# Metaformer block: linear attention, then routed expert layers over sixteen images

A Trainium2 kernel in raw Bass, and a series of changes to it. Each change is traced through the code, then its result is given.

Each engine runs its own queue, and semaphores alone order the queues. `rounds` drives sixteen steps, one per image: four written out, a `Fori` of two trips of four, and four written out again, with later stages of earlier images folded into each step through the flags `c`, `f` and `d`. The tensor queue writes transposes and products into PSUM areas such as `p_k`, `p_g`, `p_e` and `p_chan`. The scalar queue copies or exponentiates them out, the vector queue forms low halves, residual sums and statistics, and the Pool queue scales and normalises. The sync queue loads images into a ring of four `x_in` buffers and two `x_res` buffers, and stores the attention result for the expert layers that follow.

## The inputs

The reference program's inputs, by name, type and shape:

~~~text
x: float32 [16, 128, 32, 32]
L0_conv_w_qkv: float32 [768, 128]
L0_conv_w_out: float32 [128, 256]
L0_conv_b_out: float32 [128]
L0_ffn_Wr: float32 [128, 8]
L0_ffn_br: float32 [8]
L0_ffn_W1: float32 [8, 128, 128]
L0_ffn_b1: float32 [8, 128]
L0_ffn_g1: float32 [8, 128]
L0_ffn_be1: float32 [8, 128]
L0_ffn_m1: float32 [8, 128]
L0_ffn_v1: float32 [8, 128]
L0_ffn_W2: float32 [8, 128, 128]
L0_ffn_b2: float32 [8, 128]
L0_ffn_g2: float32 [8, 128]
L0_ffn_be2: float32 [8, 128]
L0_ffn_m2: float32 [8, 128]
L0_ffn_v2: float32 [8, 128]
L0_ffn_Wo: float32 [8, 128, 128]
L0_ffn_bo: float32 [8, 128]
~~~

## The kernel

This version passes the check below. Parts that the changes do not touch are left out, as marked.

~~~python
from contextlib import ExitStack
import numpy as np
import concourse.bass as bass
from concourse import mybir
F32 = mybir.dt.float32
F32R = mybir.dt.float32r
ALU = mybir.AluOpType
ACT = mybir.ActivationFunctionType
AX = mybir.AxisListType
IMAGES, C, SIDE = 16, 128, 32
PIXELS = SIDE * SIDE
CHUNKS = PIXELS // 128
HEADS, HEAD_DIM = 8, 32
LATENT = HEADS * HEAD_DIM
EXPERTS, HIDDEN = 8, 128
BANK = 512
LN_C_EPS, LN_T_EPS, BN_EPS = 1e-6, 1e-5, 1e-3
G1, V1, B1, M1, BE1, G2, V2, B2, M2, BE2 = range(10)
S1, T1, S2 = range(3)
MINUS_HALF, BN_EPS_K, ONE_C, MINUS_ONE = range(4)
CONSTANTS = {MINUS_HALF: -0.5, BN_EPS_K: BN_EPS, ONE_C: 1.0 / C, MINUS_ONE: -1.0}
TWO_MEAN, DIFFERENCE, SQUARES, BETWEEN, MINUS_MEAN, WITHIN, VARIANCE = range(7)
SHIFT, RSTD = range(2)
OF_X, OF_X1 = slice(0, 1), slice(1, 2)
def wait(engine, semaphore, count):
    if not isinstance(count, int) or count > 0:
        engine.wait_ge(semaphore, count)
def at(t, n):
    return isinstance(t, int) and t == n
def metaformer_kernel(nc, x, w_qkv, w_out, b_out, Wr, br, W1, W2, Wo, small, bo, ident_in, heads_in, out):
    SLOTS = IMAGES * EXPERTS
    L3_LAG = 4
    RING = 4
    SPREAD = 3
    BRIDGED = 6
    EARLY = 4
    LAST_PIECES = [slice(0, BANK), slice(BANK, BANK + 256), slice(BANK + 256, PIXELS)]
    MIDDLE = 6
    CONSTANTS_SET = 8 + len(CONSTANTS)
    x1_dram = nc.dram_tensor("x1_scratch", [IMAGES, C, PIXELS], F32, kind="Internal").ap()
    rows_dram = nc.dram_tensor("rows_scratch", [IMAGES + 4, 1, 3 * PIXELS], F32, kind="Internal").ap()
    route_dram = nc.dram_tensor("route_scratch", [EXPERTS, PIXELS], F32, kind="Internal").ap()
    with ExitStack() as ctx:
        def sb(name, shape, dt=F32):
            return ctx.enter_context(nc.sbuf_tensor(name, shape, dt))
        def sem(name):
            return ctx.enter_context(nc.semaphore(name))
        psum = ctx.enter_context(nc.psum_tensor("psum", [128, 8, BANK], F32))
        def banks(first, n):
            return psum[:, first:first + n, :].rearrange("p b n -> p (b n)")
# ... lines 51 to 62 left out
        def as_tokens(n):
            return route_all[:, n].rearrange("p (n c) -> p n c", n=CHUNKS)
# ... lines 65 to 71 left out
        small_sb = sb("small_sb", [HIDDEN, 10, EXPERTS])
        bn_std = sb("bn_std", [HIDDEN, 2, EXPERTS])
        bn_tmp = sb("bn_tmp", [HIDDEN, 2, EXPERTS])
        cols = sb("cols", [HIDDEN, 3, EXPERTS])
        minus_mean = sb("minus_mean", [128, 128])
        xT = sb("xT", [128, CHUNKS, C])
        x1T = sb("x1T", [128, CHUNKS, C])
        ln_wait = sb("ln_wait", [128, CHUNKS])
        const = sb("const", [128, len(CONSTANTS), 2 * CHUNKS])
        eps = sb("eps", [128, 2, CHUNKS])
        w_mean = sb("w_mean", [128, 6])
        x_res = [sb(f"x_res{p}", [C, PIXELS]) for p in range(2)]
        sb("spacer", [128, 56])
        xn_hi = [sb(f"xn_hi{p}", [C, PIXELS], F32R) for p in range(2)]
        xn_lo = [sb(f"xn_lo{p}", [C, PIXELS], F32R) for p in range(2)]
        ek = [route_all[:, j] for j in (0, 1)]
        ekT = route_all[:, 2:4].rearrange("p e (n d) -> p (e n) d", d=LATENT)
        negmax = sb("negmax", [128, 2])
        rawmax = sb("rawmax", [128, 2, 2])
        sums = [sb(f"sums{p}", [128, 2]) for p in range(2)]
        rsum = sb("rsum", [128, 2])
        gT = sb("gT", [C, LATENT])
        y_sb = sb("y_sb", [128, 2, C])
        mT_hi = sb("mT_hi", [C, C], F32R)
        mT_lo = sb("mT_lo", [C, C], F32R)
# ... lines 97 to 138 left out
        norm2_middle = sem("norm2_middle")
        norm2_last, feat_done = sem("norm2_last"), sem("feat_done")
        def rounds(engine, step):
            def valid(t):
                return dict(s=t + 3 < IMAGES, n=t + 2 < IMAGES, a=t + 1 < IMAGES, c=t >= 1, f=t >= 2, d=t >= 3)
            for t in range(4):
                step(t, t, **valid(t))
            with engine.Fori(0, 2) as i:
                for t in range(4, 8):
                    step(4 * i + t, t % 4, **valid(t))
            for t in range(IMAGES - 4, IMAGES):
                step(t, t % 4, **valid(t))
        SHARED = IMAGES - 5
        def norm2_split(image):
            return 4 if isinstance(image, int) and image >= SHARED else 0
        def in_count(u, r):
            return 4 * u - 4 * r + 16
        def stored_count(index, q):
            return 8 * index - 8 * q + 16
        featT = xT[:].rearrange("p n c -> p (n c)")
        logits = sb("logits", [128, CHUNKS, EXPERTS])
        top = sb("top", [128, CHUNKS])
        shifted = sb("shifted", [128, CHUNKS, EXPERTS])
        grown = sb("grown", [128, CHUNKS, EXPERTS])
        total = sb("total", [128, CHUNKS])
        share = sb("share", [128, CHUNKS])
        route = sb("route", [128, EXPERTS, CHUNKS])
        routeT = sb("routeT", [EXPERTS, PIXELS])
        route_rows = heads[0:EXPERTS * CHUNKS, :]
        bias_out = x1T[:].rearrange("p n c -> p (n c)")
        sb("spacer_experts", [128, 104])
        xs_in = [sb(f"xs_in{p}", [C, PIXELS]) for p in range(2)]
        xs_hi = [sb(f"xs_hi{p}", [C, PIXELS], F32R) for p in range(2)]
        xs_lo = [sb(f"xs_lo{p}", [C, PIXELS], F32R) for p in range(2)]
        h1_hi = [sb(f"h1_hi{p}", [HIDDEN, PIXELS], F32R) for p in range(2)]
        h1_lo = [sb(f"h1_lo{p}", [HIDDEN, PIXELS], F32R) for p in range(2)]
        z2_early = [sb(f"z2_early{p}", [HIDDEN, PIXELS])[:] for p in range(2)] + [
            t[:].rearrange("p n c -> p (n c)") for t in (feat, xn2T)]
        feat_most = sb("feat_most", [C, PIXELS])
        h2w = [w_raw[:, p].rearrange("p e h -> p (e h)") for p in range(3)] + [feat_most[:]]
        h2_hi = [sb(f"h2_hi{p}", [HIDDEN, PIXELS], F32R) for p in range(2)] + xn_hi
        h2_lo = [sb(f"h2_lo{p}", [HIDDEN, PIXELS], F32R) for p in range(2)] + xn_lo
        x_in = [route_all[:, 6], route_all[:, 7], z2_early[0], z2_early[1]]
        x_tokens = [xT[:], as_tokens(4), xs_in[1][:].rearrange("p (n c) -> p n c", c=C), as_tokens(5)]
        x1_tokens = [x1T[:], w_raw[:, 2]]
        def rstd_rows(t):
            return xs_in[0][:] if isinstance(t, int) and t < 4 else w_raw[:, 0].rearrange("p e h -> p (e h)")
# ... lines 186 to 215 left out
        def exists(s):
            return not isinstance(s, int) or 0 <= s < SLOTS
        block = ctx.enter_context(nc.Block())
        @block.sync
        def _(sp):
            sp.dma_start(ident[:], ident_in).then_inc(ident_loaded, 16)
            sp.dma_start(x_in[0][:, 0:BANK], x[0][:, 0:BANK]).then_inc(x0_loaded, 16)
            sp.dma_start(x_in[0][:, BANK:PIXELS], x[0][:, BANK:PIXELS]).then_inc(in_loaded[0], 16)
            sp.dma_start(small_sb[:], small).then_inc(small_loaded, 16)
            sp.dma_start(wqkv_sb[:], w_qkv.rearrange("(t p) c -> p t c", p=128)).then_inc(attn_w, 16)
            sp.dma_start(wout_sb[:], w_out).then_inc(attn_w, 16)
            sp.dma_start(heads[:], heads_in).then_inc(attn_w, 16)
            sp.dma_start(bout_sb[:], b_out).then_inc(attn_w, 16)
            sp.dma_start(x_in[1], x[1]).then_inc(in_loaded[1], 16)
            sp.dma_start(bo_sb[:], bo).then_inc(expert_w, 16)
            sp.dma_start(wr_sb[:], Wr).then_inc(expert_w, 16)
            sp.dma_start(br_sb[:], br).then_inc(expert_w, 16)
            for k, w in enumerate((W1, W2, Wo)):
                sp.dma_start(w_raw[:, k], w.rearrange("e c h -> c e h")).then_inc(expert_w, 16)
            for u in (2, 3):
                sp.dma_start(x_in[u], x[u]).then_inc(in_loaded[u], 16)
            def load_rows(b):
                sp.wait_ge(xs_made, b)
                sp.dma_start(rows[:].rearrange("p (k c) -> p k c", k=2),
                             rows_dram[b + 4].rearrange("o (k c) -> o k c", k=3)[:, 0:3:2, :].to_broadcast([128, 2, PIXELS])
                             ).then_inc(rows_loaded, 16)
            def store_rows(index, q):
                sp.wait_ge(rows_moved, index + 1)
                sp.dma_start(rows_dram[index].rearrange("o (r c) -> (o r) c", c=128), rows_out[q][:]).then_inc(rows_stored[q], 16)
            def step(t, r, s, n, a, c, f, d):
                p = r % 2
                q = 1 - p
                store_rows(t, p)
                if a:
                    sp.wait_ge(rows_stored[p], stored_count(t, p))
                    wait(sp, x_scaled, t)
                    if at(t, 0):
                        sp.wait_ge(by_head_done, 2)
                    if not isinstance(t, int):
                        sp.wait_ge(w_split, 2)
                    sp.dma_start(rstd_rows(t), rows_dram[t, 0:1, PIXELS:2 * PIXELS].to_broadcast([128, PIXELS])).then_inc(r_loaded, 16)
                if not isinstance(t, int) or t >= 2:
                    sp.wait_ge(x1_stored[p], 8 * t - 8 * p)
                if not isinstance(t, int) or t + 4 < IMAGES:
                    sp.wait_ge(xn_lo_done, t + 1)
                    sp.dma_start(x_in[r], x[t + 4]).then_inc(in_loaded[r], 16)
                if at(t, IMAGES - 3):
                    sp.wait_ge(rows_stored[0], stored_count(4, 0))
                    sp.wait_ge(x1_stored[0], 16)
                    sp.wait_ge(by_head_done, 2)
                    load_rows(0)
                    sp.dma_start(xs_in[0][:], x1_dram[0]).then_inc(xs_loaded[0], 16)
                if at(t, IMAGES - 1):
                    sp.wait_ge(rows_stored[1], stored_count(5, 1))
                    sp.wait_ge(x1_stored[1], 16)
                    sp.wait_ge(g_done, IMAGES - 1)
                    sp.dma_start(xs_in[1][:], x1_dram[1]).then_inc(xs_loaded[1], 16)
                if not isinstance(t, int) or t >= 2:
                    sp.wait_ge(x1t_done, t - 1)
                sp.dma_start(x_res[p][:], x[t]).then_inc(res_loaded[p], 16)
                if c:
                    sp.wait_ge(x1_done, t)
                    sp.dma_start(x1_dram[t - 1], x_res[q][:]).then_inc(x1_stored[q], 16)
                if at(t, IMAGES - 2):
                    load_rows(1)
            rounds(sp, step)
            for index in range(IMAGES, IMAGES + 4):
                store_rows(index, index % 2)
                if index == IMAGES + 1:
                    sp.wait_ge(x1_done, IMAGES)
                    sp.dma_start(x1_dram[IMAGES - 1], x_res[1][:]).then_inc(x1_stored[1], 16)
            sp.wait_ge(routeT_moved, 1)
            sp.dma_start(route_dram.rearrange("e (n p) -> (e n) p", p=128), route_rows).then_inc(route_stored, 16)
# ... lines 289 to 292 left out
            for p in range(2):
                sp.wait_ge(x1_stored[p], 16 * (IMAGES // 2))
                sp.wait_ge(rows_stored[p], 16 * (IMAGES // 2 + 2))
                sp.wait_ge(x1t_done, IMAGES)
                sp.dma_start(x_res[p][:], x1_dram[p]).then_inc(x1_loaded[p], 16)
            def load(b, p):
                sp.wait_ge(xs_lo_done, b - 1)
# ... lines 300 to 302 left out
                sp.wait_ge(out_done, b - 1)
                sp.dma_start(out[b - 2], x_res[p][:]).then_inc(out_stored[p], 16)
                sp.wait_ge(out_stored[p], 8 * b - 8 * p)
                sp.dma_start(x_res[p][:], x1_dram[b]).then_inc(x1_loaded[p], 16)
            with sp.Fori(0, IMAGES // 2 - 1) as i:
                for p in range(2):
                    load(2 * i + (2 + p), p)
            sp.wait_ge(out_done, IMAGES - 1)
            sp.dma_start(out[IMAGES - 2], x_res[0][:]).then_inc(out_stored[0], 16)
            sp.wait_ge(out_stored[0], 16 * (IMAGES // 2))
            for n, px in enumerate(LAST_PIECES):
                sp.wait_ge(last_done, n + 1)
                sp.dma_start(out[IMAGES - 1][:, px], x_res[1][:, px]).then_inc(out_stored[n % 2], 16)
            sp.wait_ge(out_stored[0], 16 * (IMAGES // 2 + 2))
            sp.wait_ge(out_stored[1], 16 * (IMAGES // 2))
        @block.tensor
        def _(pe):
            def step(t, r, s, n, a, c, f, d):
                p = r % 2
                q = 1 - p
                k_half(t, p, 0)
                k_half(t, p, 1)
                if at(t, 0):
                    product_by_head(1)
                    pe.wait_ge(wout_spread, 2)
                    pe.wait_ge(wk_moved, 1)
                    pe.wait_ge(first_cols_done, 1)
                    spread_scales(p_chan, S1)
                    pe.wait_ge(by_head_moved, 1)
                    turn_rows(-1, 3, p_e)
                    turn_x(2, 2, 1)
                if at(t, 1):
                    pe.wait_ge(w1_shifted, 1)
                    pe.wait_ge(cols_done, 1)
                    spread_scales(p_chan, S2)
                if c:
                    pe.wait_ge(g_moved, t)
                    heads_out()
                if f:
                    pe.wait_ge(x1_done, t - 1)
                    turn(p_chan, lambda n: x_res[p][:, 128 * n:128 * (n + 1)]).then_inc(x1t_done, 1)
                if s and not at(t, 0):
                    turn_x(t + 3, (r + 3) % 4, 2 * t + 1)
                if at(t, IMAGES - 1):
                    pe.wait_ge(exp_done, 2 * t + 1)
                    pe.wait_ge(xs_lo_done, 1)
                    half_layer1(p_k, 0, 0)
                if c:
                    pe.wait_ge(y_moved, t)
                    for j in range(2):
                        mm = pe.matmul(p_g[:, 256:384], wqkv_sb[:, j, :], y_sb[:, j, :], start=j == 0, stop=j == 1)
                    mm.then_inc(m_done, 1)
                turn_e(t, 0)
                turn_e(t, 1)
                if at(t, IMAGES - 1):
                    half_layer1(p_k, 0, 1).then_inc(l1_done, 1)
                if c:
                    pe.wait_ge(m_lo_done, t)
                    wait(pe, copy2_done, t - 1)
                    add_m(q)
                turn_e(t, 2)
                if at(t, 0):
                    pe.wait_ge(expert_w, 6 * 16)
                    shifts_through_wo()
                add_g(t, r, 0)
                turn_e(t, 3)
                if at(t, 0):
                    shift_weights()
                    turn_x(3, 3, 1)
                for i in range(1, 4):
                    add_g(t, r, i)
                turn_rows(t, r, p_e)
            def turn_x(u, k, exponentials):
                pe.wait_ge(in_loaded[k], in_count(u, k))
                pe.wait_ge(exp_done, exponentials)
                pe.wait_ge(copy1_done, u)
                turn(p_k, lambda n: x_in[k][:, 128 * n:128 * (n + 1)]).then_inc(tx_done, 1)
            def product_by_head(j):
                pe.wait_ge(w_centred, 1)
                pe.wait_ge(wout_spread, j + 1)
                pe.matmul((p_e, p_g)[j], wqkv_sb[:, 4 + j, :], wout_by_head[:, j].rearrange("p h c -> p (h c)"),
                          start=True, stop=True).then_inc(by_head_done, 1)
            def heads_out():
                for j in range(2):
                    for h in range(4):
                        mm = pe.matmul(p_g[32 * h:32 * (h + 1), 128 * j:128 * (j + 1)],
                                       gT[:, 128 * j + 32 * h:128 * j + 32 * (h + 1)],
                                       by_head[:, j, 128 * h:128 * (h + 1)], start=True, stop=True)
                mm.then_inc(y_done, 1)
            def add_m(q):
                for n in range(2):
                    px = slice(BANK * n, BANK * (n + 1))
                    pe.matmul(p_chan[:, px], mT_hi[:], xn_hi[q][:, px], start=True, stop=False)
                    pe.matmul(p_chan[:, px], mT_hi[:], xn_lo[q][:, px], start=False, stop=False)
                    mm = pe.matmul(p_chan[:, px], mT_lo[:], xn_hi[q][:, px], start=False, stop=True)
                mm.then_inc(mx_done, 1)
            def turn_rows(t, k, bank):
                pe.wait_ge(ln_done, t + 3)
                wait(pe, rows_moved, t + 1)
                if bank is p_e and not at(t, -1):
                    pe.wait_ge(e_moved, 4 * t + 4)
                pe.transpose(bank[0:3 * CHUNKS, 384:512],
                             norms[:, k].rearrange("p f k n -> p (f k n)")[:, CHUNKS:4 * CHUNKS], ident[:]).then_inc(rows_turned, 1)
            def keep_running(count):
                for _ in range(count):
                    pe.matmul(p_late[:, 0:128], minus_mean[:], minus_mean[:], start=True, stop=True)
# ... lines 409 to 412 left out
            def shift_weights():
                pe.wait_ge(scaled, 1)
                for e in range(EXPERTS):
                    pe.matmul(p_chan[:, 128 * e:128 * (e + 1)], minus_mean[:], w_raw[:, 0, e, :], start=True, stop=False)
                    mm = pe.matmul(p_chan[:, 128 * e:128 * (e + 1)], cols[:, T1, e:e + 1].to_broadcast([128, 128]), ident[:],
                                   start=False, stop=True)
                mm.then_inc(shift_done, 1)
            def shifts_through_wo():
# ... lines 421 to 425 left out
                mm.then_inc(wo_t2_done, 1)
            def turn(dst, chunk):
                return turn_part(dst, 128, chunk)
            def turn_part(dst, rows, chunk, first=0, last=CHUNKS):
                for n in range(first, last):
                    mm = pe.transpose(dst[0:rows, 128 * n:128 * (n + 1)], chunk(n), ident[:])
                return mm
            def k_half(t, p, j):
                half = slice(128 * j, 128 * (j + 1))
                if j == 0:
                    if at(t, 0):
                        pe.wait_ge(xn0_lo_done, 1)
                        pe.wait_ge(copy1_done, 2)
                        pe.wait_ge(wk_moved, 1)
                    else:
                        pe.wait_ge(xn_lo_done, t + 1)
                        pe.wait_ge(copy1_done, min(t + 3, IMAGES) if isinstance(t, int) else t + 3)
                for n in range(2):
                    px = slice(BANK * n, BANK * (n + 1))
                    if at(t, 0) and (j, n) == (0, 1):
                        pe.wait_ge(xn_lo_done, 1)
                    for w, xs in ((wkT_hi, xn_hi), (wkT_lo, xn_hi), (wkT_hi, xn_lo)):
                        mm = pe.matmul(k_out[j][:, px], w[:, half], xs[p][:, px],
                                       start=w is wkT_hi and xs is xn_hi, stop=xs is xn_lo)
                    mm.then_inc(k_done, 1)
            def turn_e(t, i):
                if i == 0:
                    pe.wait_ge(exp_done, 2 * t + 2)
                    pe.wait_ge(rows_moved, t + 1)
                if i == 3:
                    pe.wait_ge(e_moved, 4 * t + 1)
# ... lines 457 to 461 left out
                mm.then_inc(e_done, 1)
            def add_g(t, r, i):
                pe.wait_ge(e_moved, 4 * t + i + 1)
                if at(t, 0) and i == 0:
                    pe.wait_ge(bo_full_done, 1)
                for n in range(2):
                    chunk = 2 * i + n
                    mm = pe.matmul(p_g[:, 0:LATENT], x_tokens[r][:, chunk, :], ekT[:, chunk, :],
                                   start=chunk == 0, stop=chunk == CHUNKS - 1)
                if i == 3:
                    mm.then_inc(g_done, 1)
            def layer(dst, which, e, hi, lo, first, last):
# ... lines 474 to 478 left out
                return mm
            def half_layer1(dst, s, n):
                px = slice(BANK * n, BANK * (n + 1))
                for w, part in ((w_hi, xs_hi[0]), (w_lo, xs_hi[0]), (w_hi, xs_lo[0])):
                    mm = pe.matmul(dst[:, px], w[:, 0, s, :], part[:, px], start=w is w_hi and part is xs_hi[0],
                                   stop=part is xs_lo[0], skip_group_check=True)
                return mm
            def half_layer2(n):
                px = slice(BANK * n, BANK * (n + 1))
                for w, part in ((w_hi, h1_hi[0]), (w_lo, h1_hi[0]), (w_hi, h1_lo[0])):
                    mm = pe.matmul(z2[:, px], w[:, 1, 0, :], part[:, px], start=w is w_hi and part is h1_hi[0],
                                   stop=part is h1_lo[0], skip_group_check=True)
                return mm
            def layer1_into(dst, s):
                layer(dst, 0, s, xs_hi[0], xs_lo[0], True, True).then_inc(l1_done, 1)
            def layer1(s, k, image):
                e, p = k % EXPERTS, k // EXPERTS
                if e == 0:
                    pe.wait_ge(xs_lo_done, image + 1)
                wait(pe, h1_lo_done, s - 1)
                layer(z1[k % 2], 0, e, xs_hi[p], xs_lo[p], True, True).then_inc(l1_done, 1)
            def layer2(s, k):
                pe.wait_ge(h1_lo_done, s + 1)
                if isinstance(s, int) and s <= EARLY:
                    wait(pe, z2_moved, s)
                elif at(s, EARLY + 1):
                    pe.wait_ge(h2w_done, EARLY)
                elif not at(s, SLOTS - 1):
                    pe.wait_ge(h2w_done, s)
                layer(z1[(k + 1) % 2] if at(s, SLOTS - 1) else z2, 1, k % EXPERTS, h1_hi[k % 2], h1_lo[k % 2],
                      True, True).then_inc(l2_done, 1)
# ... lines 510 to 530 left out
            pe.wait_ge(x0_loaded, 16)
            turn_part(p_k, 128, lambda n: x_in[0][:, 128 * n:128 * (n + 1)], 0, 4).then_inc(x0_turned, 1)
            pe.wait_ge(in_loaded[0], 16)
            turn_part(p_k, 128, lambda n: x_in[0][:, 128 * n:128 * (n + 1)], 4, CHUNKS).then_inc(tx_done, 1)
            keep_running(5)
            pe.wait_ge(attn_w, 4 * 16)
            for j in range(2):
                mm = pe.transpose(p_chan[:, BANK + 128 * j:BANK + 128 * (j + 1)],
                                  wout_sb[:, 128 * j:128 * (j + 1)], ident[:])
            mm.then_inc(wT_done, 1)
            pe.wait_ge(wk_centred, 1)
            for k in range(2):
                mm = pe.transpose(p_chan[:, 128 * k:128 * (k + 1)], wqkv_sb[:, 2 + k, :], ident[:])
            mm.then_inc(wkT_done, 1)
            pe.wait_ge(in_loaded[1], 16)
            pe.wait_ge(copy1_done, 1)
            turn(p_k, lambda n: x_in[1][:, 128 * n:128 * (n + 1)]).then_inc(tx_done, 1)
            pe.wait_ge(ln_done, 1)
            for first in (0, 4):
                turn_part(p_tok, 128, lambda n: norms[:, 2, RSTD, 0, n:n + 1].to_broadcast([128, 128]),
                          first, first + 4).then_inc(r0_spread, 1)
            product_by_head(0)
            rounds(pe, step)
            pe.wait_ge(h1_lo_done, 1)
            turn(p_tok, lambda n: x_res[0][:, 128 * n:128 * (n + 1)]).then_inc(x1t_done, 1)
            pe.wait_ge(g_moved, IMAGES)
            heads_out()
            pe.wait_ge(x1_done, IMAGES - 1)
            half_layer1(p_k, 1, 0)
            half_layer1(p_k, 1, 1).then_inc(l1_done, 1)
            pe.wait_ge(y_moved, IMAGES)
            turn_rows(IMAGES, 0, p_g)
            for j in range(2):
                mm = pe.matmul(p_g[:, 256:384], wqkv_sb[:, j, :], y_sb[:, j, :], start=j == 0, stop=j == 1)
            mm.then_inc(m_done, 1)
            pe.wait_ge(copy2_done, IMAGES - 1)
            half_layer2(0)
            pe.wait_ge(m_lo_done, IMAGES)
            add_m(1)
            half_layer2(1).then_inc(l2_done, 1)
            pe.wait_ge(x1_done, IMAGES)
            turn(p_late, lambda n: x_res[1][:, 128 * n:128 * (n + 1)]).then_inc(x1t_done, 1)
            layer2(1, 1)
            pe.wait_ge(copy2_done, IMAGES)
            turn_rows(IMAGES + 1, 1, p_g)
            pe.wait_ge(h1_lo_done, 2)
            layer1_into(p_k, 2)
            pe.wait_ge(feat_done, IMAGES - 1)
            turn(p_chan, lambda n: feat[:, n, :]).then_inc(turned, 1)
            pe.wait_ge(rows_moved, IMAGES + 3)
            layer1_into(p_late, 3)
            layer2(2, 2)
            pe.wait_ge(feat_most_moved, 1)
            pe.wait_ge(norm2_first, IMAGES - SHARED)
            pe.wait_ge(norm2_middle, 1)
            pe.wait_ge(norm2_last, IMAGES)
            turn(p_chan, lambda n: xn2T[:, n, :]).then_inc(last_turned, 1)
            pe.wait_ge(h1_lo_done, 3)
            layer1_into(p_k, 4)
            pe.wait_ge(h1_lo_done, 4)
            pe.wait_ge(feat_moved, 1)
            for n in range(CHUNKS):
# ... lines 593 to 596 left out
            pe.wait_ge(route_done, 1)
            pe.transpose(p_chan[0:EXPERTS * CHUNKS, 0:128], route[:].rearrange("p e n -> p (e n)"), ident[:]).then_inc(routeT_done, 1)
            pe.wait_ge(rows_moved, IMAGES + 4)
            turn(p_late, lambda n: route[:, 0, n:n + 1].to_broadcast([128, 128])).then_inc(spread, 1)
            pe.wait_ge(h1_lo_done, 5)
            turn(p_k, lambda n: route[:, 1, n:n + 1].to_broadcast([128, 128])).then_inc(spread, 1)
            pe.wait_ge(z2_moved, EARLY)
            turn(p_tok, lambda n: route[:, 2, n:n + 1].to_broadcast([128, 128])).then_inc(spread, 1)
            pe.wait_ge(spread_moved[2], 1)
            layer2(4, 4)
# ... lines 607 to 627 left out
        def _(act):
            def expert_weights_high(k):
                nc.scalar.copy(w_hi[:, k].rearrange("p e h -> p (e h)"),
                               w_raw[:, k].rearrange("p e h -> p (e h)")).then_inc(w_hi_done, 1)
            def step(t, r, s, n, a, c, f, d):
                p = r % 2
                q = 1 - p
                if c:
                    act.wait_ge(g_done, t)
                    wait(act, y_done, t - 1)
                    nc.scalar.copy(gT[:], p_g[:, 0:LATENT]).then_inc(g_moved, 1)
                    move_rows(t, p, p_e)
                exp_half(t, p, 0)
                if at(t, 0):
                    move_rows(0, 0, p_e)
                exp_half(t, p, 1)
                if at(t, 0):
                    move_by_head(1)
                    copy_x(2, 2)
                if f:
                    act.wait_ge(x1t_done, t - 1)
                    wait(act, norm2_last, t - 3)
                    if at(t, 3):
                        act.wait_ge(w_split, 1)
                    nc.scalar.copy(x1_tokens[p], p_chan.rearrange("p (n c) -> p n c", c=C)).then_inc(copy2_done, 1)
                if c:
                    act.wait_ge(m_done, t)
                    wait(act, mx_done, t - 1)
                    nc.scalar.copy(mT_hi[:], p_g[:, 256:384]).then_inc(m_hi_done, 1)
                move_e(t, r, 0)
                move_e(t, r, 1)
                if s and not at(t, 0):
                    copy_x(t + 3, (r + 3) % 4)
                if at(t, IMAGES - 2):
                    first_xs_high(0)
                if at(t, IMAGES - 1):
                    h1_high(0, 0, p_k)
                    norm2_high(t - 3, q)
                if a and not at(t, 0):
                    high_part(t, (r + 1) % 4, q)
                move_e(t, r, 2)
                move_e(t, r, 3)
                if at(t, 0):
                    copy_x(3, 3)
                    high_part(t, (r + 1) % 4, q)
                    act.wait_ge(expert_w, 6 * 16)
                    expert_weights_high(2)
                if at(t, 1):
                    act.wait_ge(w1_shifted, 1)
                    expert_weights_high(0)
                if at(t, 2):
                    act.wait_ge(scaled, 2)
                    expert_weights_high(1)
                if at(t, IMAGES - 2):
                    norm2_high(t - 3, q)
            def copy_x(u, k):
                act.wait_ge(tx_done, u + 1)
                nc.scalar.copy(x_tokens[k], p_k.rearrange("p (n c) -> p n c", c=C)).then_inc(copy1_done, 1)
            def high_part(t, k, q):
                act.wait_ge(x_scaled, t + 1)
                wait(act, mx_done, t)
                nc.scalar.copy(xn_hi[q][:], x_in[k]).then_inc(xn_hi_done, 1)
            def norm2_high(image, q):
                act.wait_ge(ln_done, image + 6)
# ... lines 692 to 697 left out
            def move_by_head(j):
                act.wait_ge(by_head_done, j + 1)
                nc.scalar.copy(by_head[:, j], (p_e, p_g)[j]).then_inc(by_head_moved, 1)
            def spread_wout(j):
                act.wait_ge(wT_done, 1)
# ... lines 703 to 706 left out
            def move_rows(index, q, bank):
# ... lines 708 to 710 left out
                nc.scalar.activation(rows_out[q][:], bank[0:3 * CHUNKS, 384:512], ACT.Identity,
                                     bias=row_bias[:, 0:1]).then_inc(rows_moved, 1)
            def first_xs_high(b):
                act.wait_ge(xs_made, b + 1)
                nc.scalar.copy(xs_hi[b][:], xs_in[b][:]).then_inc(xs_hi_done, 1)
            def move_e(t, r, i):
                act.wait_ge(e_done, 4 * t + i + 1)
                if i == 0:
                    act.wait_ge(ln_done, t + 1)
                    wait(act, g_done, t)
                for n in range(2):
                    chunk = 2 * i + n
                    ins = nc.scalar.activation(ekT[:, chunk, :], e_out[i][:, LATENT * n:LATENT * (n + 1)], ACT.Identity,
                                               scale=norms[:, (r + 2) % 4, RSTD, 0, chunk:chunk + 1])
                ins.then_inc(e_moved, 1)
            def exp_half(t, p, j):
                act.wait_ge(negmax_done, 2 * t + j + 1)
                if j == 0:
                    wait(act, e_done, 4 * t)
                if j == 0:
                    wait(act, rsum_done, t - 1)
                nc.scalar.activation(ek[j], k_out[j], ACT.Exp, bias=negmax[:, j:j + 1],
                                     accum_out=sums[p][:, j:j + 1]).then_inc(exp_done, 1)
            def h1_high(s, k, src=None):
                r = k % 2
                act.wait_ge(l1_done, s + 1)
                wait(act, l2_done, s - 1)
                nc.scalar.activation(h1_hi[r][:], z1[r] if src is None else src, ACT.Relu).then_inc(h1_hi_done, 1)
            def z2_out(s):
                act.wait_ge(l2_done, s + 1)
                nc.scalar.copy(z2_early[s], z2).then_inc(z2_moved, 1)
# ... lines 742 to 746 left out
            def h2_high(s, k):
                r = k % RING
                act.wait_ge(h2w_done, s + 2 if at(s, EARLY - 1) else s + 1)
                wait(act, l3_done, s - RING + 1)
                nc.scalar.copy(h2_hi[r][:], h2w[r]).then_inc(h2_hi_done, 1)
            act.wait_ge(x0_turned, 1)
            nc.scalar.copy(x_tokens[0][:, 0:4, :], p_k[:, 0:BANK].rearrange("p (n c) -> p n c", c=C)).then_inc(x0_copied, 1)
            act.wait_ge(tx_done, 1)
            nc.scalar.copy(x_tokens[0][:, 4:CHUNKS, :], p_k[:, BANK:PIXELS].rearrange("p (n c) -> p n c", c=C)).then_inc(copy1_done, 1)
            spread_wout(0)
            act.wait_ge(wkT_done, 1)
            nc.scalar.copy(wkT_hi[:], p_chan[:, 0:LATENT]).then_inc(wk_hi_done, 1)
            copy_x(1, 1)
            act.wait_ge(x0_scaled, 1)
            nc.scalar.copy(xn_hi[0][:, 0:BANK], x_in[0][:, 0:BANK]).then_inc(xn0_hi_done, 1)
            act.wait_ge(x0_scaled, 2)
            nc.scalar.copy(xn_hi[0][:, BANK:PIXELS], x_in[0][:, BANK:PIXELS]).then_inc(xn_hi_done, 1)
            spread_wout(1)
            move_by_head(0)
            rounds(act, step)
            act.wait_ge(g_done, IMAGES)
            act.wait_ge(y_done, IMAGES - 1)
            nc.scalar.copy(gT[:], p_g[:, 0:LATENT]).then_inc(g_moved, 1)
            move_rows(IMAGES, 0, p_e)
            act.wait_ge(x1t_done, IMAGES - 1)
            act.wait_ge(norm2_first, IMAGES - 3 - SHARED)
            act.wait_ge(norm2_last, IMAGES - 3)
            nc.scalar.copy(x1T[:], p_tok).then_inc(copy2_done, 1)
            act.wait_ge(m_done, IMAGES)
            move_rows(IMAGES + 1, 1, p_g)
            act.wait_ge(mx_done, IMAGES - 1)
            nc.scalar.copy(mT_hi[:], p_g[:, 256:384]).then_inc(m_hi_done, 1)
            h1_high(1, 1, p_k)
            z2_out(0)
            act.wait_ge(x1t_done, IMAGES)
            nc.scalar.copy(xT[:], p_late).then_inc(copy2_done, 1)
            z2_out(1)
            move_rows(IMAGES + 2, 0, p_g)
            h1_high(2, 2)
            act.wait_ge(turned, 1)
            nc.scalar.mul(feat_most[:], p_chan, 1.0 / IMAGES).then_inc(feat_most_moved, 1)
            act.wait_ge(ln_done, IMAGES + 5)
            act.wait_ge(feat_done, IMAGES - 1)
# ... lines 790 to 800 left out
            act.wait_ge(routeT_done, 1)
            nc.scalar.copy(route_rows, p_chan[0:EXPERTS * CHUNKS, 0:128]).then_inc(routeT_moved, 1)
            z2_out(3)
            keep_spread(2, p_tok)
# ... lines 805 to 814 left out
            def slot(s, k, image):
# ... lines 816 to 819 left out
                if k % EXPERTS == 4 and exists(s + EXPERTS):
                    p = 1 - k // EXPERTS
                    act.wait_ge(xs_made, image + 2)
                    wait(act, l1_done, s - 4)
                    nc.scalar.copy(xs_hi[p][:], xs_in[p][:]).then_inc(xs_hi_done, 1)
            slots(act, slot)
        @block.vector
        def _(dve):
            flat = [w_raw[:, k].rearrange("p e h -> p (e h)") for k in range(3)]
            def step(t, r, s, n, a, c, f, d):
                p = r % 2
                q = 1 - p
                for j in range(2):
                    head_max(t, j)
                if c:
                    dve.wait_ge(exp_done, 2 * t)
                    nc.vector.reciprocal(rsum[:], sums[q][:]).then_inc(rsum_done, 1)
                    dve.wait_ge(rsum_done, t)
                    dve.wait_ge(y_done, t)
                    wait(dve, m_done, t - 1)
                    for j in range(2):
                        ins = nc.vector.tensor_scalar(y_sb[:, j, :], p_g[:, 128 * j:128 * (j + 1)], rsum[:, j:j + 1], None, ALU.mult)
                    ins.then_inc(y_moved, 1)
                if at(t, 0):
                    scale_weights(0)
                    halves(0, x_tokens[2], 2)
                if at(t, 1):
                    scale_weights(1)
                if n or d:
                    statistics(t, slice(0 if n else 1, 2 if d else 1))
                if at(t, 0):
                    dve.wait_ge(wo_t2_done, 1)
                    nc.vector.tensor_tensor(bo_full[:], p_g[0:EXPERTS, 256:384], bo_sb[:], ALU.add).then_inc(bo_full_done, 1)
                    dve.wait_ge(shift_done, 1)
                    dve.wait_ge(scaled, 1)
                    nc.vector.tensor_tensor(flat[0], flat[0], p_chan, ALU.add).then_inc(w1_shifted, 1)
                if c:
                    dve.wait_ge(m_hi_done, t)
                    nc.vector.tensor_tensor(mT_lo[:], p_g[:, 256:384], mT_hi[:].bitcast(F32), ALU.subtract).then_inc(m_lo_done, 1)
                if f:
                    halves(1, x1_tokens[p], t - 2)
                if c:
                    dve.wait_ge(mx_done, t)
                    dve.wait_ge(res_loaded[q], 8 * t + (0 if q else 8))
                    nc.vector.scalar_tensor_tensor(out=x_res[q][:], in0=p_chan, scalar=bout_sb[:, 0:1], in1=x_res[q][:],
                                                   op0=ALU.add, op1=ALU.add).then_inc(x1_done, 1)
                if a:
                    dve.wait_ge(xn_hi_done, t + 2)
                    nc.vector.tensor_tensor(xn_lo[q][:], x_in[(r + 1) % 4], xn_hi[q][:].bitcast(F32), ALU.subtract).then_inc(xn_lo_done, 1)
                if s:
                    halves(0, x_tokens[(r + 3) % 4], t + 3)
                if at(t, IMAGES - 1):
                    h1_low(0, 0, p_k)
                    statistics(IMAGES, OF_X1)
                    norm2_part(IMAGES - 3, x1_tokens[1])
# ... lines 875 to 889 left out
            def halves(k, tokens, image):
                halves_part(k, tokens, image, 0, CHUNKS).then_inc(stats_done[k], 1)
# ... lines 892 to 1118 left out
            def shift_xs(b, p):
                pool.wait_ge(xs_scaled, b + 1)
                nc.gpsimd.tensor_tensor(xs_in[p][:], xs_in[p][:], rows[:, 0:PIXELS], ALU.add).then_inc(xs_made, 1)
# ... lines 1122 to 1125 left out
            def split_low(b, p):
                pool.wait_ge(xs_hi_done, b + 1)
                nc.gpsimd.tensor_tensor(xs_lo[p][:], xs_in[p][:], xs_hi[p][:].bitcast(F32), ALU.subtract).then_inc(xs_lo_done, 1)
# ... lines 1129 to 1132 left out
            def step(t, r, s, n, a, c, f, d):
                q = 1 - r % 2
                if at(t, IMAGES - 2):
                    shift_xs(0, 0)
                if a:
                    scale_x(t, (r + 1) % 4)
                if n or d:
                    statistics(t, r, slice(0 if n else 1, 2 if d else 1))
                if at(t, IMAGES - 2):
                    split_low(0, 0)
                if at(t, 1):
                    low_part(2, 1)
                if at(t, 2):
                    low_part(0, 2)
                if at(t, 3):
                    low_part(1, 3)
                if d:
                    norm2(t - 3, r, x1_tokens[q], range(norm2_split(t - 3), CHUNKS))
                    add_feature(t - 3)
                if at(t, IMAGES - 3):
                    scale_xs(0, 0)
                if at(t, IMAGES - 1):
                    statistics(IMAGES, 0, OF_X1)
                    norm2(IMAGES - 3, 0, x1_tokens[1], range(norm2_split(IMAGES - 3), CHUNKS))
# ... lines 1157 to 1166 left out
            def bias_x1(b, p):
                pool.wait_ge(x1_loaded[p], 8 * b + (8 if p else 16))
                nc.gpsimd.tensor_tensor(x_res[p][:], x_res[p][:], bias_out, ALU.add).then_inc(x1_biased, 1)
# ... lines 1170 to 1198 left out
def kernel(x, L0_conv_w_qkv, L0_conv_w_out, L0_conv_b_out, L0_ffn_Wr, L0_ffn_br, L0_ffn_W1, L0_ffn_b1, L0_ffn_g1,
# ... lines 1200 to 1223 left out
    args = [nc.dram_tensor(name, a.shape, F32, kind="ExternalInput").ap() for name, a in arrays.items()]
    out = nc.dram_tensor("out_0", [IMAGES, C, PIXELS], F32, kind="ExternalOutput").ap()
# ... lines 1226 to 1229 left out
~~~

## The check

Each version is built for the chip and then run in the instruction-level simulator with its race detector on. The run must end, and the outputs must be finite and agree with the reference within bounds. A version can fail by a data race (a PSUM bank conflict among them), a semaphore race, a deadlock, NaN or inf, wrong values, a read of memory that it has not written, or a refusal by the build. The simulator fills memory that was never written with NaN and refuses most reads of bytes that still belong to an earlier tile.

## Change 1, to the kernel above

~~~diff
--- before.py
+++ after.py
@@ -81,7 +81,7 @@
         eps = sb("eps", [128, 2, CHUNKS])
         w_mean = sb("w_mean", [128, 6])
         x_res = [sb(f"x_res{p}", [C, PIXELS]) for p in range(2)]
-        sb("spacer", [128, 56])
+        sb("spacer", [128, 48])
         xn_hi = [sb(f"xn_hi{p}", [C, PIXELS], F32R) for p in range(2)]
         xn_lo = [sb(f"xn_lo{p}", [C, PIXELS], F32R) for p in range(2)]
         ek = [route_all[:, j] for j in (0, 1)]
@@ -166,7 +166,7 @@
         routeT = sb("routeT", [EXPERTS, PIXELS])
         route_rows = heads[0:EXPERTS * CHUNKS, :]
         bias_out = x1T[:].rearrange("p n c -> p (n c)")
-        sb("spacer_experts", [128, 104])
+        sb("spacer_experts", [128, 72])
         xs_in = [sb(f"xs_in{p}", [C, PIXELS]) for p in range(2)]
         xs_hi = [sb(f"xs_hi{p}", [C, PIXELS], F32R) for p in range(2)]
         xs_lo = [sb(f"xs_lo{p}", [C, PIXELS], F32R) for p in range(2)]
@@ -254,8 +254,6 @@
                     if not isinstance(t, int):
                         sp.wait_ge(w_split, 2)
                     sp.dma_start(rstd_rows(t), rows_dram[t, 0:1, PIXELS:2 * PIXELS].to_broadcast([128, PIXELS])).then_inc(r_loaded, 16)
-                if not isinstance(t, int) or t >= 2:
-                    sp.wait_ge(x1_stored[p], 8 * t - 8 * p)
                 if not isinstance(t, int) or t + 4 < IMAGES:
                     sp.wait_ge(xn_lo_done, t + 1)
                     sp.dma_start(x_in[r], x[t + 4]).then_inc(in_loaded[r], 16)
@@ -272,6 +270,7 @@
                     sp.dma_start(xs_in[1][:], x1_dram[1]).then_inc(xs_loaded[1], 16)
                 if not isinstance(t, int) or t >= 2:
                     sp.wait_ge(x1t_done, t - 1)
+                    sp.wait_ge(x1_stored[p], 8 * t - 8 * p)
                 sp.dma_start(x_res[p][:], x[t]).then_inc(res_loaded[p], 16)
                 if c:
                     sp.wait_ge(x1_done, t)
@@ -647,8 +646,6 @@
                 if f:
                     act.wait_ge(x1t_done, t - 1)
                     wait(act, norm2_last, t - 3)
-                    if at(t, 3):
-                        act.wait_ge(w_split, 1)
                     nc.scalar.copy(x1_tokens[p], p_chan.rearrange("p (n c) -> p n c", c=C)).then_inc(copy2_done, 1)
                 if c:
                     act.wait_ge(m_done, t)
~~~

The change shrinks two spacers, moves the `x1_stored[p]` wait from before the `x_in[r]` load to before the `x_res[p]` load, and drops the scalar engine's `w_split` wait at step 3. Two things are to be checked: whether every read of `w_raw[:, 2]` as weights is ordered before the copy into `x1_tokens[1]`, and whether the store from `x_res[p]` completes before its reload.

`x1_tokens[1]` is `w_raw[:, 2]`, first overwritten by the scalar copy in step 3. Its readers as weights are the scalar queue's own `expert_weights_high(2)` and the tensor queue's `shifts_through_wo()`, both in step 0, and Pool's `low_part(2, 1)` in step 1. The copy waits for `x1t_done` at 2, raised by a step 3 transpose, and matmuls complete in program order (the Trainium skill, "TensorE: Matmul & The Clock Gate"). In step 2 `high_part` already waited for `x_scaled` at 3, the count of Pool's step 2 `scale_x`, queued after `low_part(2, 1)`. Each Pool core is strict FIFO and completion takes all eight, so that read has ended without `w_split`.

The store of image `t - 2` from `x_res[p]` is issued in step `t - 1`. By then `x1_stored[p]` has (t - p)/2 stores of 16, which is `8 * t - 8 * p`: 16 at t = 2 and 3. The moved wait asks for that full count directly before the reload. The `x_in[r]` load now ahead of it touches neither `x_res` nor `x1_dram`.

Verdict: it passes the check.

Result: the version passed the check.

## Change 2, to the kernel above

~~~diff
--- before.py
+++ after.py
@@ -148,7 +148,7 @@
                     step(4 * i + t, t % 4, **valid(t))
             for t in range(IMAGES - 4, IMAGES):
                 step(t, t % 4, **valid(t))
-        SHARED = IMAGES - 5
+        SHARED = IMAGES - 7
         def norm2_split(image):
             return 4 if isinstance(image, int) and image >= SHARED else 0
         def in_count(u, r):
@@ -235,7 +235,7 @@
             for u in (2, 3):
                 sp.dma_start(x_in[u], x[u]).then_inc(in_loaded[u], 16)
             def load_rows(b):
-                sp.wait_ge(xs_made, b)
+                wait(sp, xs_made, b)
                 sp.dma_start(rows[:].rearrange("p (k c) -> p k c", k=2),
                              rows_dram[b + 4].rearrange("o (k c) -> o k c", k=3)[:, 0:3:2, :].to_broadcast([128, 2, PIXELS])
                              ).then_inc(rows_loaded, 16)
~~~

The change lowers `SHARED` from `IMAGES - 5` to `IMAGES - 7` and makes `load_rows` wait on `xs_made` through the helper `wait`, which skips a count of zero. Two things are to be checked: whether chunks 0 to 3 of every image that `norm2_split` now splits are normalised by some engine, and whether `norm2_first` reaches each count derived from `SHARED`.

`norm2_split` returns 4 for an integer image of at least `SHARED`, which is now 9. Images 9 and 10 meet this in steps 12 and 13, where Pool's `norm2` gets chunks 4 to 7 only. The printed first-half calls are the scalar queue's `norm2_high(t - 3, q)` in steps 14 and 15, for images 11 and 12, and the vector queue's `norm2_part(IMAGES - 3, x1_tokens[1])`, for image 13. No printed call takes chunks 0 to 3 of images 9 and 10.

`norm2_first` counts one per split image. The tensor wait `IMAGES - SHARED` now asks for 7, and images 11 to 15 give 5.

The stop comes sooner. On Pool, `add_feature(9)` in step 12 takes in the whole image and so needs a first count. The first `norm2_high` ends scalar step 14, behind step 13's `high_part`, which waits for `x_scaled` at 14. That count is Pool's step 13 `scale_x`, queued behind `add_feature(9)`. Each queue waits for the other with `norm2_first` at 0. The skipped `xs_made` wait for zero alters nothing.

Verdict: it deadlocks.

Result: the version deadlocked.

~~~text
DeadlockException: Deadlock detected!
simulate(): machine quiescent with 24 timeline(s) still parked — deadlock:
  Core 0: ACT waits for PL, PL waits for ACT.
  The program has branches, so an instruction said to be still to come may never run.
  Core 0: ACT is stuck at I-3367 (EventSemaphore, just before kernel.py:689): x_scaled (Sem110) is 13 and must be >= 14. PL I-5413 (TensorTensor, kernel.py:1114) would add 1, but comes 3 instructions after I-5409, where PL is stuck; 1 more instruction would add to it.
  Core 0: PL is stuck at I-5409 (EventSemaphore, just before kernel.py:1162): norm2_first (Sem173) is 0 and must be >= 1. ACT I-3417 (Activation, kernel.py:695) would add 1, but comes 33 instructions after I-3367, where ACT i
~~~

## Change 3, to the kernel above

~~~diff
--- before.py
+++ after.py
@@ -369,8 +369,12 @@
                 if at(t, 0):
                     shift_weights()
                     turn_x(3, 3, 1)
-                for i in range(1, 4):
-                    add_g(t, r, i)
+                add_g(t, r, 1)
+                if at(t, IMAGES - 1):
+                    pe.wait_ge(x1_done, IMAGES - 1)
+                    turn(p_chan, lambda n: x_res[0][:, 128 * n:128 * (n + 1)]).then_inc(x1t_done, 1)
+                add_g(t, r, 2)
+                add_g(t, r, 3)
                 turn_rows(t, r, p_e)
             def turn_x(u, k, exponentials):
                 pe.wait_ge(in_loaded[k], in_count(u, k))
@@ -435,7 +439,7 @@
                 if j == 0:
                     if at(t, 0):
                         pe.wait_ge(xn0_lo_done, 1)
-                        pe.wait_ge(copy1_done, 2)
+                        pe.wait_ge(copy1_done, 1)
                         pe.wait_ge(wk_moved, 1)
                     else:
                         pe.wait_ge(xn_lo_done, t + 1)
@@ -542,33 +546,30 @@
             for k in range(2):
                 mm = pe.transpose(p_chan[:, 128 * k:128 * (k + 1)], wqkv_sb[:, 2 + k, :], ident[:])
             mm.then_inc(wkT_done, 1)
-            pe.wait_ge(in_loaded[1], 16)
-            pe.wait_ge(copy1_done, 1)
-            turn(p_k, lambda n: x_in[1][:, 128 * n:128 * (n + 1)]).then_inc(tx_done, 1)
             pe.wait_ge(ln_done, 1)
             for first in (0, 4):
                 turn_part(p_tok, 128, lambda n: norms[:, 2, RSTD, 0, n:n + 1].to_broadcast([128, 128]),
                           first, first + 4).then_inc(r0_spread, 1)
-            product_by_head(0)
+            pe.wait_ge(in_loaded[1], 16)
+            turn(p_late, lambda n: x_in[1][:, 128 * n:128 * (n + 1)]).then_inc(tx_done, 1)
             rounds(pe, step)
-            pe.wait_ge(h1_lo_done, 1)
-            turn(p_tok, lambda n: x_res[0][:, 128 * n:128 * (n + 1)]).then_inc(x1t_done, 1)
             pe.wait_ge(g_moved, IMAGES)
             heads_out()
-            pe.wait_ge(x1_done, IMAGES - 1)
+            pe.wait_ge(h1_lo_done, 1)
             half_layer1(p_k, 1, 0)
-            half_layer1(p_k, 1, 1).then_inc(l1_done, 1)
             pe.wait_ge(y_moved, IMAGES)
-            turn_rows(IMAGES, 0, p_g)
             for j in range(2):
                 mm = pe.matmul(p_g[:, 256:384], wqkv_sb[:, j, :], y_sb[:, j, :], start=j == 0, stop=j == 1)
             mm.then_inc(m_done, 1)
+            half_layer1(p_k, 1, 1).then_inc(l1_done, 1)
             pe.wait_ge(copy2_done, IMAGES - 1)
-            half_layer2(0)
             pe.wait_ge(m_lo_done, IMAGES)
             add_m(1)
+            turn_rows(IMAGES, 0, p_g)
+            half_layer2(0)
             half_layer2(1).then_inc(l2_done, 1)
             pe.wait_ge(x1_done, IMAGES)
+            pe.wait_ge(rows_moved, IMAGES + 2)
             turn(p_late, lambda n: x_res[1][:, 128 * n:128 * (n + 1)]).then_inc(x1t_done, 1)
             layer2(1, 1)
             pe.wait_ge(copy2_done, IMAGES)
~~~

The change drops `product_by_head(0)`, moves the transpose of `x_in[1]` into `p_late`, lowers `k_half`'s first `copy1_done` wait to 1, and reorders the tensor queue's last round and tail. Two things are to be checked: whether `copy_x(1, 1)` finds the transpose of `x_in[1]` in `p_k`, and whether `by_head_done` reaches 2 with `p_e` holding the product that `move_by_head(0)` copies.

`copy_x(1, 1)` waits for `tx_done` at 2 and reads `p_k`. The first count is `x_in[0]` transposed into `p_k`; the second now comes from the transpose of `x_in[1]` into `p_late`. Before that copy nothing places `x_in[1]` in `p_k`, so `x_tokens[1]` takes other data. That is a wrong value, and it stops no queue.

`by_head_done` is raised in `product_by_head`, whose only remaining call is `product_by_head(1)` in step 0, writing `p_g`. The count ends at 1. `move_by_head(0)` passes on it and copies a `p_e` that no product of head group 0 was written to. In step 0, after `exp_half(t, p, 1)`, the scalar queue meets `move_by_head(1)`, which waits for 2.

The sync queue also waits for 2 before its first `rstd_rows(t)` load. `copy_x(2, 2)` and `move_e` are queued behind the scalar wait, so `copy1_done` stays at 2 and `e_moved` at 0, and the tensor queue cannot get past `add_g(t, r, 0)` in step 0. The reordered last round and tail are behind that point and never run: the kernel deadlocks.

Verdict: it deadlocks.

Result: the version deadlocked.

~~~text
DeadlockException: Deadlock detected!
simulate(): machine quiescent with 47 timeline(s) still parked — deadlock:
  core 0 I-2917: parked on SemWait { wait: SyncWait { sync_type: semaphore, id: 138, ant_name: Some("by_head_done"), wait_mode: sem_ge_imm, wait_value: Some(2), wait_reg: None }, receive_overhead_ns: 8 }
  core 0 I-2919: parked on DeviceAcquire { device: Engine { engine: Activation, component: WAIT_STAGE }, role: OTHER, parts: DeviceParts { mask: 65535, mode: 0 } }
  core 0 I-2921: parked on DeviceAcquire { device: Engine { engine: Activation, component: WAIT_STAGE }, role: OTHER, parts: DeviceParts { mask: 65535, mode: 0 } }
  core 0 I-3946: parked on SemWait { wait: SyncWait { sync_type: semaphore, id: 161, ant_name: Some("copy1_done"), wait_mode: sem_ge_imm, wait_value: Some(3), wait_reg: None }, receive_overhead_ns: 7 }
[cut]
~~~
